# A change to a kernel

A Trainium2 kernel in raw Bass. Each change is traced through the code before it is run; then its result is given, and at the end why.

## The inputs

From the reference program:

~~~python
kernel_name = 'mk_vit_tower_d2_tok_img256_r4_578780'
~~~

The reference program's inputs, by name, type and shape:

~~~text
x: float32 [4, 1, 1024, 64]
L0_tok_d_gamma_batched: float32 [1024, 1024]
L0_tok_Wq: float32 [64, 64]
L0_tok_bq: float32 [64]
L0_tok_Wk: float32 [64, 64]
L0_tok_bk: float32 [64]
L0_tok_Wv: float32 [64, 64]
L0_tok_bv: float32 [64]
L0_tok_Wo: float32 [64, 64]
L0_tok_bo: float32 [64]
L0_tok_prelu_a: float32 []
L0_attn_ln_gamma: float32 [64]
L0_attn_ln_beta: float32 [64]
L0_attn_Wq: float32 [64, 64]
L0_attn_bq: float32 [64]
L0_attn_Wk: float32 [64, 64]
L0_attn_bk: float32 [64]
L0_attn_Wv: float32 [64, 64]
L0_attn_bv: float32 [64]
L0_attn_Wpos: float32 [64, 64]
L0_attn_u_bias: float32 [4, 16]
L0_attn_v_bias: float32 [4, 16]
L0_attn_Wout: float32 [64, 64]
L0_attn_bout: float32 [64]
L0_ffn_ln1_w: float32 [64]
L0_ffn_ln2_w: float32 [64]
L0_ffn_wq: float32 [64, 64]
L0_ffn_wk: float32 [32, 64]
L0_ffn_wv: float32 [32, 64]
L0_ffn_wo: float32 [64, 64]
L0_ffn_router_w: float32 [8, 64]
L0_ffn_w1: float32 [8, 170, 64]
L0_ffn_w2: float32 [8, 64, 170]
L0_ffn_w3: float32 [8, 170, 64]
L1_attn_W: float32 [64, 64]
L1_attn_b: float32 [64]
L1_ffn_Wg: float32 [64, 8]
L1_ffn_bg: float32 [8]
L1_ffn_W1: float32 [8, 64, 256]
L1_ffn_b1: float32 [8, 256]
L1_ffn_W2: float32 [8, 256, 64]
L1_ffn_b2: float32 [8, 64]
~~~

## The kernel

This version passes the check below. Parts that the changes do not touch are left out, as marked.

~~~python
from contextlib import ExitStack
import numpy as np
import concourse.bass as bass
from concourse import mybir
from concourse.alu_op_type import AluOpType as ALU
F32 = mybir.dt.float32
F32R = mybir.dt.float32r
BF16 = mybir.dt.bfloat16
F16 = mybir.dt.float16
I32 = mybir.dt.int32
U32 = mybir.dt.uint32
ACT = mybir.ActivationFunctionType
X = mybir.AxisListType.X
P = 128
B, T, D = 4, 1024, 64
NC = T // P
HALF = 512
H, DH = 4, 16
E = 8
# ... lines 20 to 41 left out
PROJECTIONS = [("tok_q", 2 * D), ("tok_k", 2 * D), ("tok_v", D), ("tok_o", D), ("v", D), ("out", D), ("cosine_v", D),
               ("gelu_gate", E), ("causal_o", D), ("causal_v", 2 * DH), ("router", E), ("affine", 4)]
COLUMNS = [("identity", P), ("parts", 3), ("prelu", 1), ("b1", NG)]
# ... lines 45 to 71 left out
def build(nc, t, out):
    with ExitStack() as ctx:
        def sb(name, shape, dt=F32):
            return ctx.enter_context(nc.sbuf_tensor(name, shape, dt))
        sems = {}
        def sem(name):
            if name not in sems:
                sems[name] = ctx.enter_context(nc.semaphore(name))
            return sems[name]
        turn_cos, turn_sin = sb("turn_cos", [P, T]), sb("turn_sin", [P, T])
        columns = sb("columns_sb", [P, sum(w for _, w in COLUMNS)])
        view = parts_of(columns, COLUMNS)
        ident, parts, prelu, b1e = (view[n] for n in ("identity", "parts", "prelu", "b1"))
# ... lines 85 to 88 left out
        projections = sb("projections_sb", [D + 1, sum(w for _, w in PROJECTIONS)])
        view = parts_of(projections, PROJECTIONS)
        tok_w = {n: view["tok_" + n] for n in "qkvo"}
        wv_b, wout_b, w_d, wg_e = (view[n] for n in ("v", "out", "cosine_v", "gelu_gate"))
# ... lines 93 to 99 stand in the diff
        m_lo = region[0:D, LO].rearrange("p (w q n) -> p w q n", w=2, q=NQ)
        m_hi = region[:, HI][:, 0:2 * NQ * P].rearrange("p (w q n) -> p w q n", w=2, q=NQ)
        m_down = region[:, HI][:, 2 * NQ * P:3 * NQ * P].rearrange("p (q n) -> p q n", q=NQ)
        e_lo = region[0:D, 0:NG * P].rearrange("p (q n) -> p q n", q=NG)
# ... lines 104 to 107 left out
                (("m_lo", (D, 2 * NQ * P)), ("m_hi", (P, 3 * NQ * P)), ("e_lo", (D, NG * P)), ("e_hi", (P, 2 * NG * P)))}
        exponents = sb("exponents", [P, len(EXPONENTS), NC])
        lowest = sb("lowest", [P, NC, E])
        first_key = sb("first_key", [P, E])
# ... lines 112 to 118 stand in the diff
        area = sb("area", [P, 6 * T + 8])
        assert nc.sbuf_base == base + 4 * (6 * T + 8)
        def at(name, offset, shape, dt=F32R):
            return nc.alloc_sbuf_tensor_at(name, shape, dt, offset=base + 4 * offset)
# ... lines 123 to 134 left out
        stack_a = probsT[:].rearrange("p a b t -> p (a b t)")
# ... lines 136 to 138 left out
        vb16 = big[0:DH, at16:at16 + H]
        wpos = big[0:DH, at16 + H:at16 + H + H * 4 * D].rearrange("d (h m) -> d h m", h=H)
        pe_raw = big[:, 3072:3072 + 2 * T].rearrange("p (a t) -> p a t", a=2)
        at64 = 3072 + 2 * T
# ... lines 143 to 148 stand in the diff
        work = sb("work", [P, T])
        top8 = sb("top8", [P, NC, 8])
        cut = sb("cut", [P, 21, NC])
        repeat = sb("repeat", [1, 1], I32)
        nmax = sb("nmax", [P, 32])
        rsum = sb("rsum", [P, 32])
        h = sb("h", [P, NC, D])
        xc_at = -(-nc.sbuf_base // 32) * 32
        xc = sb("xc", [P, NC, D])
# ... lines 158 to 163 stand in the diff
        bases, roots = st[:, 4:6], st[:, 6:8]
        gl = sb("gl", [P, 5, NC, E])
        gates = sb("gates", [P, NC, E])
        gs = sb("gs", [P, 3, NC])
        S = [ctx.enter_context(nc.psum_tensor(f"scores{i}", [P, T], F32)) for i in range(2)]
        R = [ctx.enter_context(nc.psum_tensor(f"ring{i}", [P, HALF], F32)) for i in range(2)]
        C = [ctx.enter_context(nc.psum_tensor(f"context{i}", [P, HALF], F32)) for i in range(2)]
        def f(ap):
            return ap.bitcast(F32)
# ... lines 173 to 179 left out
        a_q_hi, a_q_lo, a_keys = (stack_a[:, k * T:(k + 1) * T] for k in range(3))
        rounded_wide = rounded[:].rearrange("p a t -> p (a t)")
        a_k_hi = rounded_wide
        c_stack = q2[:, 0, :], q2[:, 1, :], q2_late[:, 0, :]
        d_hi, d_lo, d_stack = q1[:, 0, 0:T], q1[:, 1, 0:T], q2_late[:, 1, :]
        x_stack = rounded[:].rearrange("p a t -> p (a t)")
# ... lines 186 to 190 left out
        raw_e_down = work[:]
        e_hi_made = big[:, 6 * T:6 * T + NG * P].bitcast(F32R)
        e_lo_made = stack_a[0:D, 0:NG * P]
# ... lines 194 to 198 left out
        below = [work[:], nc.alloc_sbuf_tensor_at("below", [P, T], F32, offset=rounded_at)[:]]
# ... lines 200 to 205 left out
        def half(j):
            return slice(j * HALF, (j + 1) * HALF)
# ... lines 208 to 213 left out
        with nc.Block() as block:
            zeroed, loaded, made = sem("zeroed"), sem("loaded"), sem("made")
            fills = [(f(v_pad[:]), 0.0)]
            fills += [(fm[D:D + 1, :], 1.0), (fm2[D:D + 1, :], 1.0)]
            fills += [(exponents[:, i], value) for i, value in enumerate(EXPONENTS)] + [(lowest[:], -3.0e38)]
            fills += [(first_key[:, e:e + 1], float(E - e)) for e in range(E)]
            @block.gpsimd
            def _(pool):
                for n, (where, value) in enumerate(fills):
# ... lines 223 to 237 left out
            def _(sp):
# ... lines 239 to 247 left out
                load(fm[0:D, :], t["xT"][0])
# ... lines 249 to 274 left out
            def _(dve):
                for i, (hi, src, lo) in enumerate(up_parts):
                    dve.wait_ge(sem("weights_hi"), i + 1)
                    nc.vector.tensor_tensor(lo, src[0:D, :], f(hi[0:D, :]), ALU.subtract).then_inc(sem("weights_lo"), 1)
                for i, (dst, src) in enumerate(down_parts):
                    hi, lo = both_halves(dst)
                    dve.wait_ge(sem("weights_hi"), i + 3)
                    nc.vector.tensor_tensor(lo, src.rearrange("p (q n) -> p q n", n=D), f(hi), ALU.subtract)\
# ... lines 283 to 285 left out
                def step(ins):
                    ins.then_inc(made, 1)
                    n[0] += 1
                    dve.wait_ge(made, n[0])
                bqv = wqT_b[:, :, D:D + 1].rearrange("d h o -> d (h o)")
                step(nc.vector.tensor_tensor(bqv, bqv, vb16, ALU.add))
                step(nc.vector.tensor_scalar(wqT_b[:], wqT_b[:], 0.125, None, ALU.mult))
                step(nc.vector.tensor_tensor(qk_raw[D:D + 1, 0, :], qk_raw[D:D + 1, 0, :], u_row[D:D + 1, :], ALU.add))
# ... lines 294 to 302 left out
                for k in range(3):
                    if k < 2:
                        src = wqk_raw[:, 0:D].rearrange("m (g t d) -> m t g d", g=2, t=2)[:, k]
                    else:
                        src = wqk_raw[:, D:D + 2 * DH].rearrange("m (g d) -> m g d", g=2)
                    src = src.rearrange("m g (o d) -> m g o d", o=1)
                    out_ = qk_c[:, k].rearrange("m x (g k d) -> m x g k d", g=2, k=DUP)
# ... lines 310 to 315 stand in the diff
                    step(nc.vector.tensor_copy(hi[:], pe_raw[:, i, :]))
                    for b in range(2):
                        step(nc.vector.tensor_tensor(low[0:D, b, :], pe_raw[0:D, i, :], f(hi[0:D, :]), ALU.subtract))
                for hh in range(H):
                    dve.wait_ge(sem("posw_ready"), hh + 1)
                    nc.vector.tensor_copy(posw[:, hh, :], R[hh % 2][0:D + 1, 0:4 * D]).then_inc(sem("posw_copied"), 1)
            @block.tensor
            def _(pe):
                pe.wait_ge(made, 2)
                for hh in range(H):
                    if hh >= 2:
                        pe.wait_ge(sem("posw_copied"), hh - 1)
                    nc.tensor.matmul(R[hh % 2][0:D + 1, 0:4 * D], wqT_b[:, hh, :], wpos[:, hh, :],
                                     start=True, stop=True).then_inc(sem("posw_ready"), 1)
        class Attend:
            def __init__(self, name, groups, causal=False, prep=False):
# ... lines 332 to 336 left out
                self.t_at = {s[1:]: i for i, s in enumerate(x for x in self.steps if x[0] == "T")}
                self.ring = [s for s in self.steps if s[0] in "TF"]
                self.slot = {s: k for k, s in enumerate(self.ring)}
                self.wide = [s for s in self.steps if s[0] in "SP"]
                self.turn = {s: k for k, s in enumerate(self.wide)}
# ... lines 342 to 345 left out
            def wait_slot(self, eng, k):
# ... lines 347 to 349 left out
                if kind == "T":
                    eng.wait_ge(self.s("lo"), self.t_at[(x, j)] + 1)
# ... lines 352 to 360 left out
            def bank(self, *step):
# ... lines 362 to 364 left out
            def tensor(self, pe, scores, values, fix=None, prepare=None, make_values=None, after_scores=None):
                for kind, x, j in self.steps:
                    if after_scores and (kind, x, j) == ("T", 0, 0):
                        after_scores()
                    if kind == "P":
                        self.wait_wide(pe, self.turn[(kind, x, j)])
                        prepare(x, j, self.bank(kind, x, j)).then_inc(self.s("prep"), 1)
                    elif kind == "S":
                        self.wait_wide(pe, self.turn[(kind, x, j)])
                        ins = scores(x)
                        if fix is None:
                            ins.then_inc(self.s("scores"), 1)
                    elif kind == "V":
                        make_values()
                    elif kind == "F":
                        self.wait_slot(pe, self.slot[(kind, x, j)])
                        fix(x, R[self.slot[(kind, x, j)] % 2]).then_inc(self.s("scores"), 1)
                    elif kind == "T":
# ... lines 383 to 386 left out
                        for a in range(w // P, 4):
                            ins = nc.tensor.transpose(R[k % 2][:, chunk(a)], probs[:, x % 2, a, chunk(j)], ident[:])
                        ins.then_inc(self.s("turned"), 1)
                    else:
# ... lines 391 to 395 left out
                        pe.wait_ge(self.s("hi"), m + 1)
                        nc.tensor.matmul(C[x % 2][:, w:HALF], values(x, j), probsT[:, 0, m % SPLIT, w:HALF],
                                         start=(x < 2 and j == 0), stop=False, skip_group_check=True)
                        pe.wait_ge(self.s("lo"), m + 1)
# ... lines 400 to 402 left out
            def take_hi(self, act, x, j):
# ... lines 404 to 407 left out
                nc.scalar.activation(probsT[:, 0, m % SPLIT, w:HALF], R[k % 2][:, w:HALF], ACT.Copy)\
                    .then_inc(self.s("hi"), 1)
            def take_lo(self, dve, x, j):
                m, k, w = self.t_at[(x, j)], self.slot[("T", x, j)], self.width(x, j)
                dve.wait_ge(self.s("hi"), m + 1)
                nc.vector.tensor_tensor(probsT[:, 1, m % SPLIT, w:HALF], R[k % 2][:, w:HALF],
                                        f(probsT[:, 0, m % SPLIT, w:HALF]), ALU.subtract).then_inc(self.s("lo"), 1)
            def n_products(self):
                return len(self.t_at)
        AB = Attend("B", 2 * H, prep=True)
# ... lines 418 to 420 left out
        with nc.Fori(0, B) as seq:
            with nc.Block() as block:
                @block.sync
                def _(sp):
# ... lines 425 to 445 left out
                    sp.dma_start(fm[0:D, :], t["xT"][bass.ds(seq + 1, 1)].rearrange("o d t -> (o d) t"))\
# ... lines 447 to 459 left out
                def _(pool):
                    def hidden_lo(name, rounds):
                        for n in range(rounds):
# ... lines 463 to 467 left out
                            nc.gpsimd.tensor_tensor(probsT[:, 1, n % SPLIT, :], hidden[:, n % 3, :],
                                                    f(probsT[:, 0, n % SPLIT, :]), ALU.subtract)\
                                .then_inc(sem(f"{name}_lo"), 1)
                    for n, (k, p) in enumerate(POWERS):
# ... lines 472 to 474 left out
                        if n == 0:
                            for i, pad in enumerate((f(q1[:, :, T:T + 1]), f(q2_late[0:D, :, T - 1:T]))):
# ... lines 477 to 479 left out
                        if n == 0:
                            turned = sem("B_prep_pool")
                            for hh in range(H):
# ... lines 483 to 486 left out
                                nc.gpsimd.tensor_tensor(work[:], cosb[:, 0, :], cosb[:, 1, :], ALU.add).then_inc(turned, 1)
                                pool.wait_ge(turned, 2 * hh + 1)
                                pool.wait_ge(sem("B_prep_act"), 3 * hh + 2)
                                nc.gpsimd.tensor_tensor(q1[D:P, hh % 2, 0:T], work[D:P, :], f(rounded_wide[D:P, :]), ALU.subtract)\
# ... lines 491 to 507 left out
                def _(pe):
                    mm = nc.tensor.matmul
                    def project(dst, w, src, k, done):
                        for j in range(2):
                            ins = mm(dst(j), w, src[0:k, half(j)], start=True, stop=True)
                        ins.then_inc(done, 1)
                    def by_token(dst, src, w, k, n, done):
# ... lines 515 to 520 stand in the diff
                        ins.then_inc(done, 1)
                    def normalise(x):
                        pe.wait_ge(sem(f"{x}_recip"), 1)
                        for i in range(NC):
                            ins = nc.tensor.transpose(S[0][0:D, chunk(i)], work[:, i * D:(i + 1) * D], ident[:])
                        ins.then_inc(sem(f"{x}_spread"), 1)
                    project(lambda j: S[0][:, half(j)], tok_w["q"][:], fm, D + 1, sem("A_q"))
                    project(lambda j: S[1][:, half(j)], tok_w["k"][:], fm, D + 1, sem("A_k"))
                    by_token(R[0], fm, tok_w["v"][:], D + 1, D, sem("A_v"))
                    pe.wait_ge(sem("A_q_hi"), 1)
                    pe.wait_ge(sem("A_split"), 2)
                    for s in range(NC + 1):
                        if s < NC:
                            if s >= 2:
                                pe.wait_ge(sem("A_gated"), s - 1)
                            for j in range(2):
                                mm(S[s % 2][:, half(j)], a_keys[:, chunk(s)], a_q_hi[:, half(j)],
                                   start=True, stop=False)
                                ins = mm(S[s % 2][:, half(j)], a_keys[:, chunk(s)], a_q_lo[:, half(j)],
                                         start=False, stop=True)
                            ins.then_inc(sem("A_scores"), 1)
                        if s >= 1:
# ... lines 543 to 545 left out
                            for j in range(2):
                                ins = mm(C[j][0:D, :], v_tok[:, s - 1, :], probs[:, 0, (s - 1) % 2, half(j)],
                                         start=(s == 1), stop=(s == NC))
                            ins.then_inc(sem("A_products"), 1)
                    pe.wait_ge(sem("A_mix_copied"), 2)
                    by_token(R[1], fm2, tok_w["o"][:], D + 1, D, sem("A_out"))
# ... lines 552 to 554 left out
                    def prepare_b(hh, k, bank):
                        w = posw[:, hh, k * P:(k + 1) * P] if k < 2 else qkw[:, hh].rearrange("m a n -> m (a n)")
                        for j in range(2):
                            ins = mm(bank[:, half(j)], w, fm[:, half(j)], start=True, stop=True)
                        return ins
                    def late_scores(dst, b, i, j0, j1):
                        mm(dst, q1[:, b, i * P + 1:(i + 1) * P + 1], k1_late[:, j0:j1], start=True, stop=False,
                           skip_group_check=True)
                        return mm(dst, q2_late[:, b, chunk(i)], k2_late[:, b, j0:j1], start=False, stop=True,
                                  skip_group_check=True)
                    def scores_b(n):
                        hh, i = n // NC, n % NC
                        b, bank = hh % 2, AB.bank("S", n, 0)
# ... lines 568 to 575 left out
                        for j0, j1 in ((0, min(edge, HALF)), (HALF, edge)):
                            if j1 > j0:
                                mm(bank[:, j0:j1], q1[:, b, chunk(i)], k1[:, j0:j1], start=True, stop=False,
                                   skip_group_check=True)
                                mm(bank[:, j0:j1], q2[:, b, chunk(i)], k2[:, b, j0:j1], start=False, stop=True,
                                   skip_group_check=True)
                        for j0, j1 in ((edge, HALF), (max(edge, HALF), T)):
                            if j1 > j0:
                                late_scores(bank[:, j0:j1], b, i, j0, j1)
                    def fix_b(n, bank):
                        hh, i = n // NC, n % NC
                        b, j1 = hh % 2, min((i + 1) * P + 2, T)
                        late_scores(bank[:, 0:j1 - i * P], b, i, i * P, j1)
                        return mm(bank[:, 256:256 + j1 - i * P], q2[D:P, b, chunk(i)], k2[D:P, b, i * P:j1],
                                  start=True, stop=True, skip_group_check=True)
                    AB.tensor(pe, scores_b, lambda x, j: v_pad[:, j, x // 2, :], fix_b, prepare_b,
                              lambda: by_token(C[0], fm, wv_b[:], D + 1, D, sem("B_v")))
                    normalise("B")
                    pe.wait_ge(sem("B_context"), 2)
# ... lines 595 to 610 stand in the diff
                        for j0, j1 in ((0, min(edge, HALF)), (HALF, edge)):
                            if j1 > j0:
                                mm(S[n % 2][:, j0:j1], c_stack[hh % 2][rows, chunk(i)], c_stack[2][rows, j0:j1],
# ... lines 614 to 620 stand in the diff
                    by_token(R[0], fm2, wo_c[:], D, D, sem("C_out"))
                    pe.wait_ge(sem("normalised"), 3)
                    turn(xn, sem("x_turned"))
                    pe.wait_ge(sem("M_fm"), 2)
                    by_token(R[0], fm, router[:], D, E, sem("M_logits"))
                    def spread_gates(name):
                        pe.wait_ge(sem(f"{name}_gates"), 1)
                        for c in range(NC):
                            ins = nc.tensor.transpose(C[c // 4][0:E, chunk(c % 4)], gates[:, c, :], ident[:])
                        ins.then_inc(sem(f"{name}_gates_turned"), 1)
                    def spread(name, n, q, j):
                        mm(R[n % 2][:], gate_rows[:, q, :], gate_stack[:, half(j)], start=True, stop=True)\
                            .then_inc(sem(f"{name}_spread_gate"), 1)
                    def down(name, m, per_half, weights):
                        j, q = m // per_half, m % per_half
                        pe.wait_ge(sem(f"{name}_lo"), m + 1)
                        mm(C[j][:], weights[:, q, :], probsT[:, 0, m % SPLIT, :], start=(q == 0), stop=False,
                           skip_group_check=True)
                        if name == "E" and q == 0:
# ... lines 640 to 648 stand in the diff
                            for c in range(4 * j, 4 * j + 4):
                                ins = nc.tensor.transpose(S[0][:, c * D:(c + 1) * D], context_sum[:, chunk(c)], ident[0:D, 0:D])
                        ins.then_inc(sem(f"{name}_by_token"), 1)
                    def gate_and_up(n):
                        if n >= 2:
                            pe.wait_ge(sem("M_hidden"), n - 1)
                        for w, done in enumerate((sem("M_gate"), sem("M_up"))):
                            up(S[n % 2][:, half(w)], m_lo[:, w, n % NQ, :], m_hi[:, w, n % NQ, :], n // NQ).then_inc(done, 1)
# ... lines 657 to 675 left out
                    turn(f_tok, sem("x_turned"))
                    pe.wait_ge(sem("D_fm"), 1)
                    by_token(R[0], fm, w_d[:], D + 1, D, sem("D_v"))
                    pe.wait_ge(sem("D_unit_x"), 2)
                    for c in range(NC):
                        ins = nc.tensor.transpose(S[0][:, chunk(c)], work[:, chunk(c)], ident[:])
                    ins.then_inc(sem("D_turned_unit"), 1)
                    pe.wait_ge(sem("D_unit_split"), 2)
                    pe.wait_ge(sem("D_unit_hi"), 1)
                    def every_row():
                        pe.wait_ge(sem("D_ok"), 1)
                        mm(S[0][0:1, 0:1], all_rows, exponents[:, 2, 0:1], start=True, stop=True)\
                            .then_inc(sem("D_all_ok"), 1)
                    def scores_d(n):
                        for j in range(2):
                            mm(S[n % 2][:, half(j)], d_stack[:, chunk(n)], d_hi[:, half(j)], start=True, stop=False)
                            ins = mm(S[n % 2][:, half(j)], d_stack[:, chunk(n)], d_lo[:, half(j)],
                                     start=False, stop=True)
                        return ins
                    AD.tensor(pe, scores_d, lambda x, j: v_d[:, j, :], after_scores=every_row)
                    pe.wait_ge(sem("D_context"), 2)
                    for c in range(NC):
                        ins = nc.tensor.transpose(S[0][:, c * D:(c + 1) * D], context_sum[:, chunk(c)], ident[0:D, 0:D])
                    ins.then_inc(sem("D_by_token"), 1)
                    pe.wait_ge(sem("normalised"), 5)
                    turn(f_tok, sem("x_turned"))
                    pe.wait_ge(sem("E_fm"), 2)
                    by_token(R[0], fm, wg_e[:], D + 1, E, sem("E_logits"))
                    def up_e(n):
                        if n >= 4:
                            pe.wait_ge(sem("E_activated"), n - 3)
                        up(S[n // 2 % 2][:, half(n % 2)], e_lo[:, n % NG, :], e_hi[:, n % NG, :], n // NG)\
# ... lines 708 to 726 left out
                def _(act):
                    fn = nc.scalar.activation
                    def copy(dst, src):
                        return fn(dst, src, ACT.Copy)
                    def softmax_of(att, width):
                        scored = []
                        def exponential():
                            if scored:
# ... lines 735 to 740 left out
                                fn(probs[:, g % 2, a, 0:w], att.bank("S", x, 0)[:, 0:w], ACT.Exp, bias=nmax[:, x:x + 1],
                                   accum_out=rsum[:, x:x + 1])\
                                    .then_inc(att.s("probs"), 1)
                        for kind, x, j in att.steps:
                            if kind == "S":
                                exponential()
                                if att is AB and x % NC == 4:
# ... lines 748 to 764 left out
                    copy(toks(v_tok[:]), R[0][:]).then_inc(sem("A_v_copied"), 1)
                    act.wait_ge(sem("A_products"), NC)
                    for j in range(2):
                        copy(fm2[0:D, half(j)], C[j][0:D, :]).then_inc(sem("A_mix_copied"), 1)
                    act.wait_ge(sem("x_turned"), 1)
                    fn(fm[0:D, :], S[0][0:D, :], ACT.Identity, bias=affine[:, 1:2], scale=affine[:, 0:1])\
                        .then_inc(sem("B_fm"), 1)
                    def values_hi(x, width, group):
                        for hh in range(H):
                            src = C[0][:, 0:NC * width].rearrange("p (c d) -> p c d", d=width)
# ... lines 775 to 778 left out
                    def round_turned():
                        if turned_due:
                            hh = turned_due.pop()
                            act.wait_ge(sem("B_prep_pool"), 2 * hh + 1)
                            copy(q1[0:D, hh % 2, 0:T], work[0:D, :]).then_inc(sem("B_prep_act"), 1)
                            if hh:
                                act.wait_ge(sem("B_prep_dve"), 4 * hh)
                            copy(rounded_wide[D:P, :], work[D:P, :]).then_inc(sem("B_prep_act"), 1)
                    def prepare_b(hh, k):
# ... lines 788 to 791 left out
                        elif k == 2:
                            act.wait_ge(sem("B_prep"), PREP * hh + k + 1)
                            act.wait_ge(sem("B_prep_pool"), 2 * hh + 2)
                            copy(rounded_wide, AB.bank("P", hh, k)[:]).then_inc(sem("B_prep_act"), 1)
                    softmax_of(AB, lambda n: T)
                    def context(x):
                        act.wait_ge(sem(f"{x}_products"), {"B": AB, "C": AC, "D": AD}[x].n_products())
                        for j in range(2):
# ... lines 800 to 810 stand in the diff
                    context("C")
                    act.wait_ge(sem("x_turned"), 3)
                    fn(fm[0:D, :], S[0][0:D, :], ACT.Identity, scale=affine[:, 3:4]).then_inc(sem("M_fm"), 1)
                    fn(x_stack[0:D, :], S[0][0:D, :], ACT.Identity, scale=affine[:, 3:4]).then_inc(sem("M_fm"), 1)
                    act.wait_ge(sem("M_shifted"), 1)
                    fn(gl[:, 1], gl[:, 1], ACT.Exp).then_inc(sem("M_exp"), 1)
                    def gates_hi(name):
                        act.wait_ge(sem(f"{name}_gates_turned"), 1)
                        act.wait_ge(sem(f"{name}_cleared"), 1)
                        for j in range(2):
                            copy(gate_stack[0:E, half(j)], C[j][0:E, :]).then_inc(sem(f"{name}_gates_hi"), 1)
# ... lines 822 to 826 left out
                    def experts_sum(name, per_half):
                        for j in range(2):
                            act.wait_ge(sem(f"{name}_down"), per_half * (j + 1))
                            copy(context_sum[:, half(j)], C[j][D:P, :]).then_inc(sem(f"{name}_sum_copied"), 1)
                    for n in range(2 * NQ + 1):
                        if n < 2 * NQ:
# ... lines 833 to 835 left out
                            fn(activated[:, n % 3, :], S[n % 2][:, half(0)], ACT.Silu).then_inc(sem("M_silu"), 1)
# ... lines 837 to 842 left out
                    copy(fm[0:D, :], S[0][0:D, :]).then_inc(sem("D_fm"), 1)
                    act.wait_ge(sem("D_v"), 1)
                    copy(v_d[:, :, 0:D], R[0][:].rearrange("p (c d) -> p c d", d=D)).then_inc(sem("D_v_hi"), 1)
                    act.wait_ge(sem("D_turned_unit"), 1)
                    copy(d_hi, S[0][:]).then_inc(sem("D_unit_hi"), 1)
                    for x in range(NC):
                        act.wait_ge(AD.s("scores"), x + 1)
                        fn(probs[:, x // 4, x % 4, :], S[x % 2][:], ACT.Copy, accum_out=sums[:, x:x + 1])\
# ... lines 851 to 855 left out
                    for k in range(COUNTS):
                        act.wait_ge(sem("D_threshold"), k + 1)
                        for x in range(BY_VECTOR, NC):
                            if k == 0 and x == BY_VECTOR:
                                act.wait_ge(sem("D_halved"), NC - BY_VECTOR)
                            fn(unread[:, 3 + x - BY_VECTOR, :], halved[x], ACT.Sign, bias=threshold[k % 2][:, x:x + 1],
                               scale=-1.0, accum_out=count[:, x:x + 1]).then_inc(sem("D_signs"), 1)
                    def sparse_exp(x):
                        act.wait_ge(AD.s("sparse"), x + 1)
                        row = probs[:, x // 4, x % 4, :]
                        fn(row, row, ACT.Exp, accum_out=rsum[:, x:x + 1]).then_inc(AD.s("probs"), 1)
# ... lines 867 to 875 left out
                    copy(fm[0:D, :], S[0][0:D, :]).then_inc(sem("E_fm"), 1)
                    copy(x_stack[0:D, :], S[0][0:D, :]).then_inc(sem("E_fm"), 1)
                    act.wait_ge(sem("E_shifted"), 1)
                    fn(gl[:, 1], gl[:, 1], ACT.Exp).then_inc(sem("E_exp"), 1)
                    for n in range(2 * NG + 1):
                        if n < 2 * NG:
# ... lines 882 to 884 left out
                            fn(activated[:, n % 3, :], S[n // 2 % 2][:, half(n % 2)], ACT.Gelu, bias=b1e[:, n % NG:n % NG + 1])\
                                .then_inc(sem("E_activated"), 1)
                        if n == 0:
                            act.wait_ge(sem("E_gates_turned"), 1)
                            for j in range(2):
                                copy(fm2[0:E, half(j)], C[j][0:E, :]).then_inc(sem("E_gates_copied"), 1)
# ... lines 891 to 895 left out
                def _(dve):
                    v = nc.vector
                    own, n_own = sem("dve_own"), [0]
                    def step(ins):
                        ins.then_inc(own, 1)
                        n_own[0] += 1
                        dve.wait_ge(own, n_own[0])
                    def before_step(ins):
                        ins.then_inc(own, 1)
# ... lines 905 to 923 left out
                        v.tensor_reduce(nmax[:, n:n + 1], att.bank("S", n, 0)[:, 0:width], X, ALU.max, negate=True)\
# ... lines 925 to 973 left out
                    def gates_lo(name):
                        for j in range(2):
                            dve.wait_ge(sem(f"{name}_gates_hi"), j + 1)
                            v.tensor_tensor(gate_stack[D // 2:D // 2 + E, half(j)], C[j][0:E, :],
                                            f(gate_stack[0:E, half(j)]), ALU.subtract).then_inc(sem(f"{name}_gates_lo"), 1)
# ... lines 979 to 981 left out
                    def experts_sum(name):
                        for j in range(2):
                            dve.wait_ge(sem(f"{name}_sum_copied"), j + 1)
                            v.tensor_tensor(context_sum[:, half(j)], C[j][0:D, :], context_sum[:, half(j)], ALU.add)\
                                .then_inc(sem(f"{name}_summed"), 1)
                        dve.wait_ge(sem(f"{name}_by_token"), 1)
                        return v.tensor_tensor(toks(h[:]), toks(h[:]), S[0][:, 0:HALF], ALU.add)
                    dve.wait_ge(sem("A_q_hi"), 1)
                    v.tensor_tensor(a_q_lo, S[0][:], f(a_q_hi), ALU.subtract).then_inc(sem("A_split"), 1)
                    dve.wait_ge(sem("A_k_hi"), 1)
                    v.scalar_tensor_tensor(a_keys, f(a_k_hi), parts[:, 0:1], S[1][:], ALU.mult, ALU.add)\
# ... lines 993 to 1000 left out
                    y = R[1][:]
                    step(v.tensor_scalar(toks(sq[:]), y, 0.0, prelu[:, 0:1], ALU.min, ALU.mult))
                    dve.wait_ge(sem("stored"), 16 * seq + 16)
                    step(v.scalar_tensor_tensor(toks(h[:]), y, 0.0, toks(sq[:]), ALU.max, ALU.add))
# ... lines 1005 to 1007 left out
                    def prepare_b(hh, k):
                        b, bank, done = hh % 2, AB.bank("P", hh, k), sem("B_prep_dve")
                        dve.wait_ge(sem("B_prep"), PREP * hh + k + 1)
                        if k < 2:
# ... lines 1012 to 1015 left out
                            v.tensor_tensor(cosb[:, k, :], bank[:], (turn_cos, turn_sin)[k][:], ALU.mult).then_inc(done, 1)
                        else:
                            dve.wait_ge(sem("B_prep_act"), 3 * hh + 3)
                            v.scalar_tensor_tensor(q2[D:P, b, :], f(rounded_wide[0:D, :]), parts[0:D, 1:2], bank[0:D, :],
                                                   ALU.mult, ALU.add).then_inc(done, 1)
                            v.scalar_tensor_tensor(k2[D:P, b, :], f(rounded_wide[D:P, :]), parts[D:P, 2:3], bank[D:P, :],
                                                   ALU.mult, ALU.add).then_inc(done, 1)
                    content_due = []
                    for kind, x, j in AB.steps:
# ... lines 1025 to 1031 left out
                        elif kind == "F":
                            i, k, bank = x % NC, AB.slot[("F", x, 0)], AB.bank("S", x, 0)
                            w = min(P + 1, T - i * P)
                            dve.wait_ge(AB.s("scores"), x + 1)
                            v.copy_predicated(bank[:, i * P:i * P + w], late_mask[:, 0:w], R[k % 2][:, 0:w])\
                                .then_inc(AB.s("fixed"), 1)
                            dve.wait_ge(AB.s("fixed"), 2 * x + 1)
                            v.copy_predicated(bank[:, i * P:i * P + w], next_mask[:, 0:w],
                                              R[k % 2][:, 256:256 + w]).then_inc(AB.s("fixed"), 1)
# ... lines 1041 to 1048 left out
                    step(v.tensor_tensor(toks(h[:]), R[0][:], toks(h[:]), ALU.add))
                    center(h[:])
                    step(root_base(0, 1e-5))
                    power(root_base(1, 1e-6 * 1e-5, 1.0 + 1e-6))
# ... lines 1053 to 1078 stand in the diff
                            dve.wait_ge(AC.s("scores"), x + 1)
                            row_max(AC, x, (x % NC + 1) * P)
                        elif kind == "T":
                            AC.take_lo(dve, x, j)
                    normalise("C")
                    dve.wait_ge(sem("C_out"), 1)
                    step(v.tensor_tensor(toks(f_tok[:]), R[0][:], toks(f_tok[:]), ALU.add))
                    squares_of(f_tok[:])
                    power(root_base(0, 1e-6))
                    scaled(xn[:], f_tok[:], roots[:, 0]).then_inc(sem("normalised"), 1)
                    x_lo("M")
                    dve.wait_ge(sem("M_logits"), 1)
                    v.tensor_copy(gl[:, 0], R[0][:, 0:NC * E].rearrange("p (c e) -> p c e", e=E))\
# ... lines 1092 to 1094 left out
                    v.tensor_tensor(gl[:, 1], gl[:, 0], e_bcast(gs[:, 0]), ALU.subtract).then_inc(sem("M_shifted"), 1)
                    dve.wait_ge(sem("M_exp"), 1)
                    step(v.tensor_reduce(gs[:, 0], gl[:, 1], X, ALU.add))
# ... lines 1098 to 1101 left out
                    step(v.tensor_reduce(gs[:, 0], gates[:], X, ALU.add))
                    step(v.tensor_scalar(gs[:, 0], gs[:, 0], 1e-9, None, ALU.add))
# ... lines 1104 to 1106 left out
                    for n in range(2 * NQ):
# ... lines 1108 to 1111 left out
                        v.tensor_tensor(gated[:, n % 3, :], activated[:, n % 3, :], R[n % 2][:], ALU.mult)\
# ... lines 1113 to 1116 left out
                        v.tensor_tensor(hidden[:, n % 3, :], gated[:, n % 3, :], S[n % 2][:, half(1)], ALU.mult)\
                            .then_inc(sem("M_hidden"), 1)
                    step(v.tensor_tensor(h[:], h[:], f_tok[:], ALU.add))
# ... lines 1120 to 1124 left out
                    scaled(f_tok[:], xc[:], roots[:, 0]).then_inc(sem("normalised"), 1)
# ... lines 1126 to 1128 left out
                    twice = work[:].rearrange("p (c r d) -> p c r d", c=NC, r=2)
# ... lines 1130 to 1132 left out
                    v.tensor_tensor(v_d[:, :, D:P], R[0][:].rearrange("p (c d) -> p c d", d=D), f(v_d[:, :, 0:D]),
                                    ALU.subtract).then_inc(sem("D_v_lo"), 1)
                    dve.wait_ge(sem("D_unit_hi"), 1)
                    v.tensor_tensor(d_lo, S[0][:], f(d_hi), ALU.subtract).then_inc(sem("D_unit_split"), 1)
                    v.scalar_tensor_tensor(d_stack, f(d_hi), parts[:, 0:1], S[0][:], ALU.mult, ALU.add)\
# ... lines 1138 to 1150 left out
                    step(v.scalar_tensor_tensor(above, squares, 1.0 / T, above, ALU.mult, ALU.subtract))
# ... lines 1152 to 1227 left out
                    with dve.If(dve.value_load(repeat[0:1, 0:1]) != 0):
                        taken = sem("D_taken")
                        for n in range(NC):
                            src = probs[:, n // 4, n % 4, :]
                            for k in range(TOPK // 8):
                                at = 2 * (TOPK // 8 * n + k)
                                v.max(top8[:, 0, :], src if k == 0 else work[:]).then_inc(taken, 1)
# ... lines 1235 to 1256 left out
                    scaled(f_tok[:], xc[:], roots[:, 0]).then_inc(sem("normalised"), 1)
# ... lines 1258 to 1263 left out
                    v.tensor_tensor(gl[:, 1], gl[:, 0], e_bcast(gs[:, 0]), ALU.subtract).then_inc(sem("E_shifted"), 1)
# ... lines 1265 to 1289 left out
def tables():
# ... lines 1291 to 1307 left out
    parts = -np.stack([np.arange(P) >= D, copy % 2 == 1, copy >= 2], axis=1).astype(np.float32)
# ... lines 1309 to 1369 left out
~~~

## The check

Each version is built for the chip and then run in the instruction-level simulator with its race detector on. The run must end, and the outputs must be finite and agree with the reference within bounds. A version can fail by a data race, a semaphore race, a deadlock, NaN or inf, wrong values, a read of memory that it has not written, or a refusal by the build. The simulator fills memory that was never written with NaN and refuses most reads of bytes that still belong to an earlier tile.

## Change 1, to the kernel above

~~~diff
--- before.py
+++ after.py
@@ -93,7 +93,7 @@
         wo_c, wv_c, router, affine = (view[n][0:D] for n in ("causal_o", "causal_v", "router", "affine"))
         posw = sb("posw", [D + 1, H, 4 * D])
         qkw = sb("qkw", [D + 1, H, 2, D])
-        qk_c = sb("qk_c", [D, 3, 2, P])
+        qk_hi, qk_lo = sb("qk_hi", [P, 3, 2, P], F32R), sb("qk_lo", [D, 3, 2, P], F32R)
         b2e = sb("b2e", [E, D])
         region = sb("region", [P, 2 * NQ * P + 3 * NQ * P], F32R)
         LO, HI = slice(0, 2 * NQ * P), slice(2 * NQ * P, 5 * NQ * P)
@@ -112,7 +112,6 @@
         fm = sb("fm", [D + 1, T])
         fm2 = sb("fm2", [D + 1, T])
         context_sum = sb("context_sum", [D, T])
-        v_tok = sb("v_tok", [P, NC, D])
         v_d = sb("v_d", [P, NC, P], F32R)
         v_pad = sb("v_pad", [P, NC, H, P], F32R)
         base = -(-nc.sbuf_base // 32) * 32
@@ -143,6 +142,7 @@
         u_row = big[0:D + 1, at64:at64 + D]
         qk_raw = big[0:D + 1, at64 + D:at64 + 3 * D].rearrange("m (a n) -> m a n", a=2)
         wqk_raw = big[0:D, at64 + 3 * D:at64 + 4 * D + 2 * DH]
+        qk_c = context_sum[:, 0:6 * P].rearrange("m (k x n) -> m k x n", k=3, x=2)
         activated, gated, hidden = (big[:, 3 * i * HALF:3 * (i + 1) * HALF].rearrange("p (b t) -> p b t", b=3)
                                     for i in range(3))
         cosb = sb("cosb", [P, 2, T])
@@ -158,6 +158,7 @@
         sq = sb("sq", [P, NC, D])
         assert nc.sbuf_base == xc_at + 4 * 2 * NC * D
         f_tok = sb("f_tok", [P, NC, D])
+        v_tok = f_tok
         xn = sq
         st = sb("st", [P, 8, NC])
         shift, total, unit = st[:, 0], st[:, 1], st[:, 2]
@@ -310,6 +311,9 @@
                     for x, d0, s0, w in ((0, 0, 0, DH), (1, 0, DH // 2, DH // 2), (1, DH // 2, 0, DH // 2)):
                         step(nc.vector.tensor_copy(out_[:, x, :, :, d0:d0 + w],
                                                    src[:, :, :, s0:s0 + w].to_broadcast([D, 2, DUP, w])))
+                step(nc.vector.tensor_copy(qk_hi[0:D], qk_c))
+                step(nc.vector.tensor_copy(qk_hi[D:P], f(qk_hi[0:D])))
+                step(nc.vector.tensor_tensor(qk_lo[:], qk_c, f(qk_hi[0:D]), ALU.subtract))
                 step(nc.vector.tensor_copy(ident_bf[:], ident[:]))
                 step(nc.vector.tensor_copy(region[D:P, 0:NQ * P], big[D:P, 0:NQ * P]))
                 for i, (hi, low) in enumerate(((k1, k2), (k1_late, k2_late))):
@@ -515,6 +519,9 @@
                         for c in range(NC):
                             ins = mm(dst[:, c * n:(c + 1) * n], src[0:k, chunk(c)], w, start=True, stop=True)
                         ins.then_inc(done, 1)
+                    def up(bank, lo, hi, j):
+                        mm(bank, hi, x_stack[:, half(j)], start=True, stop=False)
+                        return mm(bank, lo, x_stack[0:D, half(j)], start=False, stop=True)
                     def turn(src, done):
                         for c in range(NC):
                             ins = nc.tensor.transpose(S[0][0:D, chunk(c)], src[:, c, :], ident[:])
@@ -595,16 +602,21 @@
                     by_token(R[0], fm2, wout_b[:], D + 1, D, sem("B_out"))
                     pe.wait_ge(sem("normalised"), 2)
                     turn(xn, sem("x_turned"))
-                    pe.wait_ge(sem("C_fm"), 1)
-                    for k in range(3):
-                        if k == 2:
-                            pe.wait_ge(sem("C_rope"), 2)
-                        project(lambda j: (R[j][:] if k == 1 else S[0][:, half(j)]), qk_c[:, k, 0, :], fm, D,
-                                sem("C_proj"))
-                        project(lambda j: (C[j][:] if k == 1 else S[1][:, half(j)]), qk_c[:, k, 1, :], fm, D,
-                                sem("C_proj"))
-                    pe.wait_ge(sem("C_rope"), 8)
+                    def project_c(k, x, banks):
+                        for j in range(2):
+                            ins = up(banks[j], qk_lo[:, k, x, :], qk_hi[:, k, x, :], j)
+                        ins.then_inc(sem("C_proj"), 1)
+                    pe.wait_ge(sem("C_rope"), 1)
+                    project_c(1, 0, [R[j][:] for j in range(2)])
+                    project_c(1, 1, [C[j][:] for j in range(2)])
+                    pe.wait_ge(sem("C_fm"), 2)
+                    project_c(0, 0, [S[0][:, half(j)] for j in range(2)])
+                    project_c(0, 1, [S[1][:, half(j)] for j in range(2)])
+                    pe.wait_ge(sem("C_rope"), 5)
                     by_token(C[0], fm, wv_c[:], D, 2 * DH, sem("C_v"))
+                    for x in range(2):
+                        pe.wait_ge(sem("C_rope"), 7 + x)
+                        project_c(2, x, [S[x][:, half(j)] for j in range(2)])
                     def scores_c(n):
                         hh, i = n // NC, n % NC
                         rows, edge = slice(D * (hh // 2), D * (hh // 2) + D), (i + 1) * P
@@ -614,7 +626,7 @@
                                    start=True, stop=False, skip_group_check=True)
                         return mm(S[n % 2][:, chunk(i)], ident_bf[:], future[:], start=False, stop=True,
                                   skip_group_check=True)
-                    pe.wait_ge(sem("C_rope"), 14)
+                    pe.wait_ge(sem("C_rope"), 15)
                     AC.tensor(pe, scores_c, lambda x, j: v_pad[:, j, x // 2, :])
                     normalise("C")
                     pe.wait_ge(sem("C_context"), 2)
@@ -640,9 +652,6 @@
                             mm(C[j][0:D, :], b2e[:], fm2[0:E, half(j)], start=False, stop=False, skip_group_check=True)
                         mm(C[j][:], weights[:, q, :], probsT[:, 1, m % SPLIT, :], start=False,
                            stop=(q == per_half - 1), skip_group_check=True).then_inc(sem(f"{name}_down"), 1)
-                    def up(bank, lo, hi, j):
-                        mm(bank, hi, x_stack[:, half(j)], start=True, stop=False)
-                        return mm(bank, lo, x_stack[0:D, half(j)], start=False, stop=True)
                     def sum_by_token(name):
                         for j in range(2):
                             pe.wait_ge(sem(f"{name}_summed"), j + 1)
@@ -800,11 +809,12 @@
                             copy(context_sum[:, half(j)], C[j][D:P, :]).then_inc(sem(f"{x}_ctx_copied"), 1)
                     context("B")
                     act.wait_ge(sem("x_turned"), 2)
-                    fn(fm[0:D, :], S[0][0:D, :], ACT.Identity, scale=affine[:, 2:3]).then_inc(sem("C_fm"), 1)
-                    for k in range(3):
-                        act.wait_ge(sem("C_rope"), (3, 9, 13)[k])
+                    for dst in (x_stack, fm):
+                        fn(dst[0:D, :], S[0][0:D, :], ACT.Identity, scale=affine[:, 2:3]).then_inc(sem("C_fm"), 1)
+                    for n, k in enumerate((1, 0, 2)):
+                        act.wait_ge(sem("C_rope"), (6, 10, 14)[n])
                         copy(stack_a[:, k * T:(k + 1) * T], work[:]).then_inc(sem("C_rounded"), 1)
-                        if k == 1:
+                        if k == 0:
                             act.wait_ge(sem("C_v"), 1)
                             values_hi("C", 2 * DH, lambda hh: hh // 2)
                     softmax_of(AC, lambda n: (n % NC + 1) * P)
@@ -1053,26 +1063,34 @@
                     scaled(xn[:], xc[:], roots[:, 1]).then_inc(sem("normalised"), 1)
                     step(scaled(f_tok[:], xc[:], roots[:, 0]))
                     a, b = cosb[:, 0, :], cosb[:, 1, :]
-                    rope, n_rope = sem("C_rope"), 0
+                    rope, n_rope = sem("C_rope"), [0]
+                    def rope_step(ins):
+                        ins.then_inc(rope, 1)
+                        n_rope[0] += 1
+                    dve.wait_ge(sem("C_fm"), 1)
+                    rope_step(v.scalar_tensor_tensor(x_stack[D:P, :], S[0][0:D, :], affine[:, 2:3], f(x_stack[0:D, :]),
+                                                     ALU.mult, ALU.subtract))
                     dve.wait_ge(sem("rope_loaded"), 32)
-                    for k in range(3):
-                        for dst, table, banks in ((a, turn_cos, R if k == 1 else S[0]), (b, turn_sin, C if k == 1 else S[1])):
-                            dve.wait_ge(sem("C_proj"), 2 * k + (1 if dst is a else 2))
-                            if dst is a and k:
-                                dve.wait_ge(rope, n_rope)
+                    def split_c(n, k):
+                        dve.wait_ge(sem("C_rounded"), n + 1)
+                        rope_step(v.scalar_tensor_tensor(c_stack[k], f(stack_a[:, k * T:(k + 1) * T]),
+                                                         parts[:, 2:3] if k == 2 else parts[:, 1:2], work[:], ALU.mult, ALU.add))
+                    order = (1, 0, 2)
+                    for n, k in enumerate(order):
+                        for x, (dst, table) in enumerate(((a, turn_cos), (b, turn_sin))):
+                            dve.wait_ge(sem("C_proj"), 2 * n + x + 1)
+                            if n and x == 0:
+                                dve.wait_ge(rope, n_rope[0])
                             if k == 1:
                                 for j in range(2):
-                                    v.tensor_tensor(dst[:, half(j)], banks[j][:], table[:, half(j)], ALU.mult)\
-                                        .then_inc(rope, 1)
+                                    rope_step(v.tensor_tensor(dst[:, half(j)], (R, C)[x][j][:], table[:, half(j)], ALU.mult))
                             else:
-                                v.tensor_tensor(dst, banks[:], table[:], ALU.mult).then_inc(rope, 1)
-                            n_rope += 2 if k == 1 else 1
-                        dve.wait_ge(rope, n_rope)
-                        v.tensor_tensor(work[:], a, b, ALU.add).then_inc(rope, 1)
-                        dve.wait_ge(sem("C_rounded"), k + 1)
-                        v.scalar_tensor_tensor(c_stack[k], f(stack_a[:, k * T:(k + 1) * T]), parts[:, 2 if k == 2 else 1:3 if k == 2 else 2],
-                                               work[:], ALU.mult, ALU.add).then_inc(rope, 1)
-                        n_rope += 2
+                                rope_step(v.tensor_tensor(dst, S[x][:], table[:], ALU.mult))
+                        if n:
+                            split_c(n - 1, order[n - 1])
+                        dve.wait_ge(rope, n_rope[0])
+                        rope_step(v.tensor_tensor(work[:], a, b, ALU.add))
+                    split_c(2, 2)
                     values_lo("C", 2 * DH, lambda hh: hh // 2)
                     for kind, x, j in AC.steps:
                         if kind == "S":
~~~

### Trace

1. The diff, hunk by hunk.
   - `qk_c` [D,3,2,P] is dropped; `qk_hi` [P,3,2,P] and `qk_lo` [D,3,2,P] in F32R appear.
   - `v_tok` loses its own tensor.
   - `qk_c` becomes a view of `context_sum[:, 0:6*P]`.
   - `v_tok = f_tok`.
   - Setup on DVE gains three steps filling `qk_hi` and `qk_lo`.
   - `up` moves earlier in the PE program.
   - PE's C projections use `project_c` in the order k = 1, 0, 2, with waits on `C_rope` 1, 5, 7, 8, 15 and on `C_fm` 2; banks R, C, S.
   - The old `up` is removed.
   - ACT writes `x_stack` and then `fm` (two `C_fm` increments), and waits on `C_rope` 6, 10, 14.
   - DVE gains a residual step into `x_stack[D:P]` and a delayed `split_c`.

2. Space. `qk_hi` and `qk_lo` take 2 × 3072 B. The old `qk_c` gave back 3072 B and `v_tok` 2048 B, since a tensor's bytes are reserved on all partitions. Growth is 1024 B per partition. The total cannot be formed, because allocations are left out. The shift is a multiple of 32, so the `base` and `xc_at` asserts keep their form.

3. Setup writes. `out_ = qk_c[:, k].rearrange(...)` now lands in `context_sum`, 768 of its 1024 columns, on D partitions. All 768 columns are filled by the three copies per k: x=0 covers 0:DH, and x=1 covers both halves. Then `qk_hi[0:D]` is copied from `qk_c`, `qk_hi[D:P]` from `f(qk_hi[0:D])`, and `qk_lo` is the difference. Each is wrapped in `step`, which waits on its own `made` count, so every same-engine read after write has a semaphore. The Trainium skill asks for that on VectorE.

   Both inputs of the subtract start at partition 0, so the quadrant hang condition does not arise. The upper rows are a copy of already rounded values, so both halves hold the same hi part. `context_sum` is next written by ACT in the loop, in a later Block. No printed setup line uses it otherwise.

4. Does the longer `made` chain disturb another waiter? The printed one is PE's `pe.wait_ge(made, 2)`, met by earlier steps; increments come in the order of DVE's own waits. Other setup engines' lines are left out.

5. `v_tok = f_tok`, same [P,NC,D] F32. ACT writes it with `copy(toks(v_tok[:]), R[0][:])`; PE reads it in the A products. The first printed DVE write to `f_tok` is `step(scaled(f_tok[:], xc[:], roots[:, 0]))`, after B. That lies behind `A_out`, hence behind all A products. At the next sequence, old reads of `f_tok` (`turn(f_tok, ...)`) sit in the previous pass of the Block. The output tensor guarded by `stored` is `h`, not `f_tok`. No live value is overwritten.

6. Count `C_rope` on DVE.
   - Residual: 1.
   - n=0, k=1: R[0], R[1] give 2, 3; C[0], C[1] give 4, 5; the add gives 6.
   - n=1, k=0: waits for 6, products 7 and 8, `split_c(0, 1)` gives 9, add 10.
   - n=2, k=2: waits for 10, products 11 and 12, `split_c(1, 0)` 13, add 14.
   - `split_c(2, 2)`: 15.

   ACT's (6, 10, 14) are exactly the three adds. PE's 5 is the last read of C[1], 7 and 8 are the last reads of S[0] and S[1] for k=0, and 15 is the last split. Every constant agrees.

7. Count `C_proj`. `project_c(1,0)` 1, `(1,1)` 2, `(0,0)` 3, `(0,1)` 4, `(2,0)` 5, `(2,1)` 6. DVE waits `2 * n + x + 1`: 1, 2, 3, 4, 5, 6. Bank choice matches: (R, C) for k=1, S[x] otherwise.

8. Can the engines block each other? DVE's 9 needs `C_rounded` 1, which ACT gives after rope 6. ACT's second copy needs 10, then `C_v` 1. PE issues `C_v` after rope 5 and before its wait for 7. DVE's 11 needs `C_proj` 5, which needs rope 7; that is produced without ACT's second copy. DVE's 13 needs `C_rounded` 2, incremented before `values_hi`. ACT then waits for 14, and DVE's 15 needs `C_rounded` 3. There is no cycle.

9. Buffer reuse.
   - `work`: the add of n=1 follows `split_c(0, 1)`, which read `work`, with `dve.wait_ge(rope, 9)` between; ACT's read closed with `C_rounded` 1. The n=2 add has the same shape, with wait 13.
   - `a` and `b`: rewritten after `dve.wait_ge(rope, n_rope[0])` at 6 and at 10, past the adds that read them.
   - `stack_a`: each k has its own T columns.
   - `c_stack[k]`: k=1 is written first, but its readers wait for 15.

10. PSUM writes. R and C for k=1 follow rope 1, which sits behind B's context and output reads on DVE and ACT. S[0] for k=0 follows `C_fm` 2 (both ACT reads) and rope 1 (DVE's read). C[0] for `wv_c` follows rope 5. S[x] for k=2 follows 7+x. Each `up` opens with start=True and closes with stop=True in one bank of 512 fp32, so no two groups share a bank.

11. `x_stack` for k=1: rows 0:D by ACT at `C_fm` 1, rows D:P by DVE at rope 1. DVE waited on `C_fm` 1, so PE's `C_rope` 1 covers both. The residual has one PSUM input and one SBUF input, which VectorE permits. `x_stack` is `rounded`; B's prep readers of it finished before B's scores. The next writer, M's ACT line, waits for `x_turned` 3, after C's products.

12. Does the residual collide with ACT? DVE reads `S[0][0:D, :]` after `C_fm` 1, while ACT's second pass of `for dst in (x_stack, fm)` reads the same two banks and quadrants. Nothing orders these two reads. The Trainium skill's PSUM page says that any two engines on one bank × quadrant collide on silicon, reads against reads included. No bytes change and neither is a write, so it is not a memory-order race in the ordinary sense. Whether the simulator reports two reads is not shown by the code. This stays open as the one real exposure.

13. Arithmetic. The two matmuls of `up` give hi·(x_hi + x_lo) + lo·x_hi; the dropped term is lo·x_lo, second order. The residual is `S*scale - hi` with ACT's scale `affine[:, 2:3]`, the same column. `parts` columns per k are unchanged. Values should hold.

14. Weighing. Counts, banks, buffer reuse and progress all close. The riskiest new access is the DVE read of `S[0]` beside ACT's read. PE's overwrite of that bank is held by `pe.wait_ge(sem("C_fm"), 2)` and rope 1, so data cannot be wrong. Only a checker that counts two reads of one bank as a conflict would stop it, which would be B. The forecast is a pass with that reservation.

Verdict before the run: it passes the check (chance of passing: 66 in 100).

### Result

The version failed with a data race.

~~~text
PsumBankConflict: PSUM bank conflict (core 0): DVE READ(scores0) and the earlier Activation READ(scores0) both use PSUM bank 0, partitions 0-31, and nothing orders them: the earlier instruction is Activation instruction #131 and engine DVE is only synchronized with Activation instructions through #130.
Prior Instruction I-3326 : ACT Activation out=[dt.float32@fm_set:[[1024, 64], [1, 1024]]] in=[dt.float32@scores0_set:[[1024, 64], [1, 1024]], 0, dt.float32@projections_sb_set+690:[[692, 64], [1, 1]], 0] func=ActivationFunctionType.Identity  update:S[C_fm]++1
Current Instruction I-4485 : DVE TensorScalarPtr wait:S[C_fm]>=1 out=[dt.float32r@rounded_set+65536:[[1024, 64], [1, 1024]]] in=[dt.float32@scores0_set:[[1024, 64], [1, 1024]], dt.float32@projections_sb_set+690:[[692, 64], [1, 1]], dt.float32@rounded_set:[[1024, 64], [1, 1024]]] op0=AluOpType.mult reverse0=False op1=AluOpType.subtract reverse1=False apply_transpose=False is_tensor_scalar_addr=False is_scalar_tensor_tensor=True is_tensor_tensor_scan=False negate_second_output=False  update:S[C_rope]++1
~~~

## Trying a fix

Step 12 found it. DVE's I-4485, released by `C_fm` 1, reads `scores0` beside ACT #131 (I-3326), whose output `fm_set` marks it as the second `C_fm` copy. DVE is synchronized only through #130, so its wait must count both copies.

~~~diff
--- before.py
+++ after.py
@@ -1068,5 +1068,5 @@
                         ins.then_inc(rope, 1)
                         n_rope[0] += 1
-                    dve.wait_ge(sem("C_fm"), 1)
+                    dve.wait_ge(sem("C_fm"), 2)
                     rope_step(v.scalar_tensor_tensor(x_stack[D:P, :], S[0][0:D, :], affine[:, 2:3], f(x_stack[0:D, :]),
                                                      ALU.mult, ALU.subtract))
~~~

With `C_fm` 2, both ACT reads of `S[0]` end before DVE's residual reads it. Neither ACT copy needs `C_rope`, so no cycle arises, and no count or space changes. PE's wait for `C_rope` 1 still covers both halves of `x_stack`. The remaining risk is a second fault hidden behind this stop, likely in left-out users of `f_tok` or in the delayed splits; the printed lines show none. Chance of passing: 87 in 100.

The patched version passed the check.

The run confirms that a wait for both `C_fm` copies orders the two reads; the patched version was not run on a chip. It cures the fault and gives up the overlap of residual and `fm` copy: PE's k=1 projections, held by `C_rope` 1, now also follow that copy. "its wait must count both copies" is too strong: ACT could hold the `fm` copy until `C_rope` 1 instead.

## Why change 1 failed

The Trainium skill's PSUM page decides: two engines may not access one bank × quadrant at once, reads against reads included. It measured ScalarE and VectorE reads raising `PSUM_COLLISION`, with mostly wrong data. Before the change DVE read `S[0]` here only behind `C_proj`, whose matmuls followed the single ACT copy. On a chip, overlapping reads would do harm; this kernel was not run there.

The trace in hindsight. Step 12 cited the right rule, then discounted it: "No bytes change and neither is a write, so it is not a memory-order race in the ordinary sense." The check's list names a data race and no bank conflict, but the cited page counts two reads as a collision, and the result files the conflict as a data race. A printed wait for 1 against two increments was enough, with that page, to forecast the failure.

Step 14 compounds it: "so data cannot be wrong" is false, since colliding reads mostly return wrong data, and "Only a checker" is false for the same reason. Step 10 uses `C_fm` 2 and rope 1 correctly, but in the failing version these order PE's later overwrite and not the two readers. In the patched version rope 1 lies behind both copies. Step 11's "B's prep readers of it finished before B's scores" is false as worded: `q1` has two buffers for four heads, indexed by `hh % 2`, so the prep of the later heads has to follow scores of earlier ones. Its conclusion holds, because ACT writes `x_stack` here only after `x_turned` 2, which lies behind all of B. The recounts in steps 6 and 7 agree with the code and still hold, since the patch changes no increment.

To carry over. When a change adds an access to a PSUM bank that another engine also uses, check that the two engines' accesses to that bank × quadrant are ordered, reads included, and that this holds for every access of the first engine that could overlap.
